# A change to a kernel

A Trainium2 kernel in Tile. Each change is traced through the code before it is run; then its result is given, and at the end why.

## The inputs

From the reference program:

~~~python
kernel_name = 'mk_conv_preact_d4_conv_nhwc192_a2f46e'
~~~

The reference program's inputs, by name, type and shape:

~~~text
x: float32 [8, 56, 56, 192]
L0_conv_p_w: float32 [576, 192]
L0_conv_p_b: float32 [576]
L0_conv_q_w: float32 [576, 192]
L0_conv_q_b: float32 [576]
L0_conv_v_w: float32 [576, 192]
L0_conv_v_b: float32 [576]
L0_conv_o_w: float32 [192, 576]
L0_conv_o_b: float32 [192]
L0_conv_slope: float32 [1, 576]
L0_conv_t1_w0: float32 [32, 1]
L0_conv_t1_b0: float32 [32]
L0_conv_t1_ws: float32 [3, 32, 32]
L0_conv_t1_bs: float32 [3, 32]
L0_conv_t1_wo: float32 [576, 32]
L0_conv_t1_bo: float32 [576]
L0_conv_t2_w0: float32 [32, 1]
L0_conv_t2_b0: float32 [32]
L0_conv_t2_ws: float32 [3, 32, 32]
L0_conv_t2_bs: float32 [3, 32]
L0_conv_t2_wo: float32 [576, 32]
L0_conv_t2_bo: float32 [576]
L1_conv_Wv: float32 [192, 192]
L1_conv_Wa: float32 [192, 486]
L1_conv_ba: float32 [486]
L1_conv_Wp: float32 [192, 192]
L1_conv_bp: float32 [192]
L2_conv_W_uv: float32 [192, 896]
L2_conv_b_uv: float32 [896]
L2_conv_gq_g: float32 [128]
L2_conv_gq_b: float32 [128]
L2_conv_gk_g: float32 [128]
L2_conv_gk_b: float32 [128]
L2_conv_lq_g: float32 [128]
L2_conv_lq_b: float32 [128]
L2_conv_lk_g: float32 [128]
L2_conv_lk_b: float32 [128]
L2_conv_rel_bias: float32 [225]
L2_conv_W_proj: float32 [384, 192]
L2_conv_b_proj: float32 [192]
L3_conv_A: float32 [192, 192]
L3_conv_Bv: float32 [192]
L3_conv_Cv: float32 [192]
L3_conv_Dv: float32 [192]
L3_conv_res_scale: float32 [1]
~~~

## The kernel

This version passes the check below. Parts that the changes do not touch are left out, as marked.

~~~python
from contextlib import ExitStack
import numpy as np
import concourse.bass as bass
import concourse.tile as tile
from concourse import mybir
F32 = mybir.dt.float32
AF = mybir.ActivationFunctionType
ALU = mybir.AluOpType
AX = mybir.AxisListType
PSUM = bass.MemoryType.PSUM
DRAM = bass.MemoryType.DRAM
C = 192
CP = 96
H = 56
HW = H * H
EPS = 1e-5
class Ctx:
    def __init__(self, tc):
        self.tc, self.nc, self.n = tc, tc.nc, 0
    def tile(self, pool, shape, tag, bufs=None):
        self.n += 1
        kw = {} if bufs is None else {"bufs": bufs}
        return pool.tile(list(shape), F32, tag=tag, name=f"{tag}_{self.n}", **kw)
def dma_queue(nc, i):
    return (nc.sync, nc.scalar)[i % 2]
class GroupNorm:
    def __init__(self, cx, es, gmat):
        self.cx = cx
        nc = cx.nc
        pool = es.enter_context(cx.tc.tile_pool(name="gn_c", bufs=1))
        self.g = cx.tile(pool, [CP, CP], "gmat")
        nc.sync.dma_start(self.g, gmat)
        self.eps = cx.tile(pool, [CP, 1], "eps")
        nc.vector.memset(self.eps, EPS)
        self.small = es.enter_context(cx.tc.tile_pool(name="gn_s", bufs=2))
    def __call__(self, xt, psum, tag="gn"):
        cx, nc = self.cx, self.cx.nc
        rstd = cx.tile(self.small, [CP, 2], "rstd")
        nbias = cx.tile(self.small, [CP, 2], "nbias")
        st = cx.tile(self.small, [CP, 2, 7, 6], "st")
        mv = cx.tile(self.small, [CP, 2, 2], "mv")
        for k in range(2):
            for j in range(7):
                nc.vector.bn_stats(st[:, k, j, :], xt[:, k, j * 448 : (j + 1) * 448])
            nc.vector.bn_aggr(mv[:, k, :], st[:, k, :, :].rearrange("p a b -> p (a b)"))
        mean = cx.tile(self.small, [CP, 2], "mean")
        nc.vector.tensor_copy(mean, mv[:, :, 0])
        gm = cx.tile(psum, [CP, 2], tag)
        nc.tensor.matmul(gm, self.g, mean, start=True, stop=True)
        gms = cx.tile(self.small, [CP, 2], "gms")
        nc.vector.tensor_copy(gms, gm)
        dev = cx.tile(self.small, [CP, 2], "dev")
        nc.vector.tensor_tensor(dev, mean, gms, ALU.subtract)
        nc.vector.tensor_tensor(dev, dev, dev, ALU.mult)
        nc.vector.tensor_tensor(dev, dev, mv[:, :, 1], ALU.add)
        gv = cx.tile(psum, [CP, 2], tag)
        nc.tensor.matmul(gv, self.g, dev, start=True, stop=True)
        sd = cx.tile(self.small, [CP, 2], "sd")
        nc.scalar.activation(sd, gv, AF.Sqrt, bias=self.eps)
        nc.vector.reciprocal(rstd, sd)
        nc.vector.scalar_tensor_tensor(nbias, gms, -1.0, rstd, ALU.mult, ALU.mult)
# ... lines 62 to 261 stand in the diff
    v[111] = 0.0
# ... lines 263 to 280 stand in the diff
            f"{t}_w0": i[f"{p}{t}_w0"].reshape(32, 1),
            f"{t}_b0": i[f"{p}{t}_b0"].reshape(32, 1),
# ... lines 283 to 289 stand in the diff
    return bass.AP(ap.tensor, ap.offset, [list(ap.ap[0]), *(list(d) for d in dims)])
def layer1(cx, xin, xout, w, consts):
    tc, nc = cx.tc, cx.nc
    B = len(xin)
    HD, KK, HEADS = 32, 9, 6
    N = 28
    NX = 14
    NG = 8
    NT, NR = 7, 4
    TW = NR * N
    NP = NX * KK
    W1 = H + 1
    HK = HEADS * KK
    scale = 0.25 * HD ** (-0.5)
    with ExitStack() as es:
        gn = GroupNorm(cx, es, consts["gmat"])
        cp = es.enter_context(tc.tile_pool(name="l1c", bufs=1))
        dp = es.enter_context(tc.tile_pool(name="l1d", bufs=3, space=DRAM))
        wv = cx.tile(cp, [CP, 2, C], "wv")
        nc.sync.dma_start(wv, w["Wv"].rearrange("(k p) c -> p k c", p=CP))
        wa = cx.tile(cp, [CP + 1, 2, KK * HK], "wa")
        nc.scalar.dma_start(wa[0:CP], w["Wa"].rearrange("(k p) c -> p k c", p=CP))
        nc.scalar.dma_start(wa[CP : CP + 1, 0], w["ba"])
        wp = cx.tile(cp, [CP, 2, C], "wp")
        nc.sync.dma_start(wp, w["Wp"].rearrange("(k p) c -> p k c", p=CP))
        bp = cx.tile(cp, [CP, 2], "bp")
        nc.scalar.dma_start(bp, w["bp"])
        xcs = [cx.tile(cp, [CP, 2, 2 * NR, N, KK], f"xc{i}") for i in range(2)]
        for xc in xcs:
            nc.vector.memset(xc[:, :, :, 0, :], 0.0)
        pools = [cx.tile(cp, [CP + 1, 2, 2 * NR, N], f"pool{i}") for i in range(2)]
        for pool4 in pools:
            nc.vector.memset(pool4[CP : CP + 1, 0], 4.0)
        bds = [cx.tile(cp, [NP, NG, NX, HK], f"bd{i}") for i in range(2)]
        for bd in bds:
            nc.gpsimd.memset(bd, 0.0)
        xp = es.enter_context(tc.tile_pool(name="l1x", bufs=2))
        wk = es.enter_context(tc.tile_pool(name="l1w", bufs=2))
        ps = es.enter_context(tc.tile_pool(name="l1p", bufs=2, space=PSUM))
        def load(b):
            xt = cx.tile(xp, [CP, 2, HW], "xt")
            for k in range(2):
                nc.sync.dma_start(xt[:, k], xin[b][:, k])
            return xt
        def patches(c):
            b, t0, nt, _ = chunks[c]
            xc, pool4 = xcs[c % 2], pools[c % 2]
            xt, (rstd, nbias) = xts[b], norms[b]
            y0, ny = NR * t0, NR * nt
            if t0 == 0:
                nc.gpsimd.memset(xc[:, :, 0, :, 0:3], 0.0)
            for k in range(2):
                s, o = rstd[:, k : k + 1], nbias[:, k : k + 1]
                v = xt[:, k].rearrange("p (y x) -> p y x", x=H)
                for q in range(KK):
                    i, j = divmod(q, 3)
# ... lines 346 to 348 left out
                    src = v[:, row : row + 2 * (ny - ry) - 1 : 2, x0 : x0 + 2 * (N - rx) - 1 : 2]
                    dst = xc[:, k, ry:ny, rx:, q]
                    if k == 0:
                        nc.scalar.activation(dst, src, AF.Identity, bias=o, scale=s)
                    else:
                        affine(nc.vector, dst, src, s, o)
                acc = pool4[0:CP, k, 0:ny]
                p = [xc[:, k, 0:ny, :, q] for q in (4, 5, 7, 8)]
                nc.gpsimd.tensor_tensor(acc, p[0], p[1], ALU.add)
                nc.gpsimd.tensor_tensor(acc, acc, p[2], ALU.add)
                nc.gpsimd.tensor_tensor(acc, acc, p[3], ALU.add)
        def attention(n):
            c, r0 = place[n]
            pool4 = pools[c % 2]
            pa = cx.tile(ps, [TW, HK, KK], "b")
            for k in range(2):
                nk = CP + 1 - k
                nc.tensor.matmul(
                    pa,
                    pool4[0:nk, k, r0 : r0 + NR, :],
                    wa[0:nk, k, :],
# ... lines 370 to 372 left out
            shape = [TW, HK, KK]
            top = cx.tile(wk, [TW, HK], "top")
            nc.vector.tensor_reduce(top, pa, AX.X, ALU.max)
            at = cx.tile(wk, shape, "at")
            nc.vector.tensor_tensor(at, pa, top.unsqueeze(2).to_broadcast(shape), ALU.subtract)
            nc.scalar.activation(at, at, AF.Exp, scale=scale)
            den = cx.tile(wk, [TW, HK], "den")
            nc.vector.tensor_reduce(den, at, AX.X, ALU.add)
            nc.vector.reciprocal(den, den)
            aq = cx.tile(wk, [TW, KK, HK], "aq")
            nc.vector.tensor_tensor(
                aq.rearrange("n q f -> n f q"), at, den.unsqueeze(2).to_broadcast(shape), ALU.mult
            )
            ad = cx.tile(dp, [TW, KK, HK], "ad")
            nc.sync.dma_start(ad, aq)
            return ad
        def spread(n, ad):
            bd = bds[n % 2]
            av = ad.rearrange("(g x) q f -> x q g f", x=NX)
            for x in range(NX):
                nc.sync.dma_start(bd[x * KK : (x + 1) * KK, :, x, :], av[x])
        def values(n):
            c, r0 = place[n]
            xc = xcs[c % 2]
            v = cx.tile(wk, [NP, NG, C], "v")
            for r in range(NR):
                pv = cx.tile(ps, [NP, 2, C], "v")
                for u in range(2):
                    for k in range(2):
                        nc.tensor.matmul(
                            pv[:, u, :],
                            xc[:, k, r0 + r, u * NX : (u + 1) * NX, :],
# ... lines 405 to 408 left out
                nc.scalar.copy(v[:, 2 * r : 2 * r + 2, :], pv)
            return v
        def attend(n, v, before):
            bd = bds[n % 2]
            now = [cx.tile(ps, [CP, 8, W1], f"y{c}") for c in range(2)]
            for g in range(NG):
                r, half = divmod(g, 2)
                x0 = N * half
                parts = []
                if r:
                    parts.append((now, 2 * r - 1, 0, 3))
                else:
                    parts.append((now, 0, 1, 2))
                    if before is not None:
                        parts.append((before, 7, 0, 1))
                for banks, row, i0, ni in parts:
                    for c in range(2):
                        for j0, nj in ((0, 2), (2, 1)):
                            for u in range(3):
                                h = 3 * c + u
                                rows = slice(u * HD, (u + 1) * HD)
                                nc.tensor.matmul(
                                    sub(banks[c][rows, row, x0 + j0 :], (2, NX), (W1, ni), (1, nj)),
                                    v[:, g, h * HD : (h + 1) * HD],
                                    sub(bd[:, g, 0, h * KK + 3 * i0 + j0 :], (HK, NX), (3, ni), (1, nj)),
                                    start=(g == 0 and banks is now and j0 == 0),
                                    stop=True,
                                    skip_group_check=True,
                                )
            return now
        def fold(xt, t, banks):
            ys = cx.tile(wk, [CP, 2, 8, H], "ys")
            for c in range(2):
                nc.scalar.copy(ys[:, c], banks[c][:, :, 1:])
            for m in range(2):
                pf = cx.tile(ps, [CP, 8 * H], "b")
                for k in range(2):
                    nc.tensor.matmul(
                        pf, wp[:, k, m * CP : (m + 1) * CP], ys[:, k], start=(k == 0), stop=(k == 1)
                    )
                xv = xt[:, m, t * 8 * H : (t + 1) * 8 * H]
                nc.vector.scalar_tensor_tensor(xv, pf, bp[:, m : m + 1], xv, ALU.add, ALU.add)
        def store(b, xt):
# ... lines 452 to 467 left out
        banks = None
        for n, (b, t) in enumerate(strips):
# ... lines 470 to 483 left out
            banks = now
# ... lines 485 to 497 left out
def layer2(cx, xin, xout, w, consts):
    tc, nc = cx.tc, cx.nc
    B = len(xin)
    E, S, WT = 384, 128, 64
    NCH = (HW + 127) // 128
    UNITS = [(4 * u, min(4, NCH - 4 * u)) for u in range((NCH + 3) // 4)]
    with ExitStack() as es:
        gn = GroupNorm(cx, es, consts["gmat"])
        cp = es.enter_context(tc.tile_pool(name="l2c", bufs=1))
        dp = es.enter_context(tc.tile_pool(name="l2d", bufs=1, space=DRAM))
# ... lines 508 to 510 left out
        def load(pool, b):
            xt = cx.tile(pool, [CP, 2, HW], "xt")
            for k in range(2):
                nc.sync.dma_start(xt[:, k], xin[b][:, k])
            return xt
        def normalize(b, xt, xw):
            for k in range(2):
                s, o = norms[:, b, 0, k : k + 1], norms[:, b, 1, k : k + 1]
                for r in range(7):
                    src = xt[:, k, r * 448 : (r + 1) * 448].rearrange("p (i v j) -> p v i j", i=8, j=8)
                    dst = xw[0:CP, k, r * 448 : (r + 1) * 448].rearrange("p (v i j) -> p v i j", i=8, j=8)
                    if r % 2:
                        nc.scalar.activation(dst, src, AF.Identity, bias=o, scale=s)
                    else:
                        affine(nc.vector, dst, src, s, o)
        with ExitStack() as ps1:
            c1 = ps1.enter_context(tc.tile_pool(name="l2c1", bufs=1))
            xp = ps1.enter_context(tc.tile_pool(name="l2x1", bufs=2))
            wk = ps1.enter_context(tc.tile_pool(name="l2w1", bufs=3))
            psa = ps1.enter_context(tc.tile_pool(name="l2a1", bufs=3, space=PSUM))
            psk = ps1.enter_context(tc.tile_pool(name="l2k1", bufs=1, space=PSUM))
# ... lines 532 to 602 left out
        c2 = es.enter_context(tc.tile_pool(name="l2c2", bufs=1))
        psb = es.enter_context(tc.tile_pool(name="l2b", bufs=8, space=PSUM))
# ... lines 605 to 614 left out
        bias = cx.tile(c2, [128, WT], "bias")
# ... lines 616 to 624 left out
        tables = []
        with tc.tile_pool(name="l2t", bufs=1) as tp:
# ... lines 627 to 643 left out
        xp = es.enter_context(tc.tile_pool(name="l2x", bufs=2))
        wp = es.enter_context(tc.tile_pool(name="l2xw", bufs=1))
        wk = es.enter_context(tc.tile_pool(name="l2w", bufs=2))
        n_unit = 0
        xt = load(xp, 0)
# ... lines 649 to 777 left out
def layer3(cx, xin, xout, w, consts):
    tc, nc = cx.tc, cx.nc
    B = len(xin)
    G = 2 if B % 2 == 0 else 1
    NS = G * H + G
    with ExitStack() as es:
        gn = GroupNorm(cx, es, consts["gmat"])
        cp = es.enter_context(tc.tile_pool(name="l3c", bufs=1))
# ... lines 786 to 793 left out
        bv, cv = vec[:, 0, :], vec[:, 1, :]
        xp = es.enter_context(tc.tile_pool(name="l3x", bufs=2))
        hp = es.enter_context(tc.tile_pool(name="l3h", bufs=1))
        wk = es.enter_context(tc.tile_pool(name="l3w", bufs=2))
        psc = es.enter_context(tc.tile_pool(name="l3p", bufs=3, space=PSUM))
        psg = es.enter_context(tc.tile_pool(name="l3g", bufs=2, space=PSUM))
        def load(g):
            xt = cx.tile(xp, [CP, 2, G, HW], "xt")
            for i in range(G):
                for k in range(2):
                    nc.sync.dma_start(xt[:, k, i], xin[g * G + i][:, k])
            return xt
# ... lines 806 to 829 left out
        def step(h, t):
            ps = cx.tile(psc, [CP, 2, NS], "h")
            for m in range(2):
                for k in range(2):
                    nc.tensor.matmul(
                        ps[:, m, :],
                        am[:, k, m * CP : (m + 1) * CP],
                        h[:, k, t - 1, :],
                        start=(k == 0),
                        stop=(k == 1),
                    )
            nc.vector.tensor_tensor(h[:, :, t, :], ps, h[:, :, t, :], ALU.add)
# ... lines 842 to 857 left out
        xt = load(0)
        for g in range(B // G):
            nxt = load(g + 1) if g + 1 < B // G else None
            hh = cx.tile(hp, [CP, 2, H, NS], "hh")
# ... lines 862 to 877 left out
    cx = Ctx(tc)
    B = d["x"].shape[0]
    with ExitStack() as es:
        dp = es.enter_context(tc.tile_pool(name="mid", bufs=1, space=DRAM))
# ... lines 882 to 884 left out
        ims.append([out[b] for b in range(B)])
# ... lines 886 to 892 left out
    B = x.shape[0]
# ... lines 894 to 915 left out
~~~

## The check

Each version is built for the chip and then run in the instruction-level simulator with its race detector on. The run must end, and the outputs must be finite and agree with the reference within bounds. A version can fail by a data race, a semaphore race, a deadlock, NaN or inf, wrong values, a read of memory that it has not written, or a refusal by the build. The simulator fills memory that was never written with NaN and refuses most reads of bytes that still belong to an earlier tile. Tile gives a tile its slot at its first write; tiles of one tag take their slots in the order in which the code first writes them, while other ready work may be reordered; a deadlock over slots is found when the kernel is built. The race detector takes semaphore waits and drains, with what follows from them, as order. Queue order serves between TensorE's matmuls and transposes, except in the row-tile case below; on another engine it does not order a compute instruction's write after an earlier compute instruction's read, whatever the distance. It also counts as data races, when nothing orders them, two engines on one PSUM bank and 32-partition quadrant, reads included; two matmuls from different row tiles of one tiling mode into one bank and quadrant; and two Pool instructions in which different Q7 cores both read or both write the same 16 partitions, the cores being counted from each operand's start partition. A wait on an engine's compute instruction covers its earlier compute instructions. Most reads of SBUF or PSUM bytes last written under another tensor's name are refused, padding included.

## Change 1, to the kernel above

~~~diff
--- before.py
+++ after.py
@@ -62,200 +62,470 @@
         return rstd, nbias
 def affine(eng, out, in_, scale, bias):
     eng.tensor_scalar(out, in_, scale, bias, ALU.mult, ALU.add)
+CA, CB = 128, 64
+HH, HQ = H // 2, HW // 2
+def image_dma(queue, dram, xa, xb, store=False):
+    parts = [(xa[0:CP], dram[:, 0]), (xa[CP:CA], dram[0 : CA - CP, 1])]
+    for h in range(2):
+        parts.append((xb[h * CB : (h + 1) * CB], dram[CA - CP :, 1, h * HQ : (h + 1) * HQ]))
+    for s, d in parts:
+        if store:
+            queue.dma_start(d, s)
+        else:
+            queue.dma_start(s, d)
+def sub(ap, *dims):
+    return bass.AP(ap.tensor, ap.offset, [list(ap.ap[0]), *(list(d) for d in dims)])
+class GroupNormSplit:
+    def __init__(self, cx, es, gmat):
+        self.cx = cx
+        nc = cx.nc
+        pool = es.enter_context(cx.tc.tile_pool(name="gs_c", bufs=1))
+        self.g = cx.tile(pool, [128, 2, 2, 128], "gmat")
+        nc.sync.dma_start(self.g, gmat)
+        self.eps = cx.tile(pool, [128, 1], "eps")
+        nc.vector.memset(self.eps, EPS)
+        self.small = es.enter_context(cx.tc.tile_pool(name="gs_s", bufs=2))
+    def spread(self, psum, tag, v):
+        nc = self.cx.nc
+        ps = self.cx.tile(psum, [128, 2], tag)
+        for m in range(2):
+            for k in range(2):
+                nc.tensor.matmul(
+                    ps[:, m : m + 1], self.g[:, k, m, :], v[:, k : k + 1], start=(k == 0), stop=(k == 1)
+                )
+        return ps
+    def __call__(self, xa, xb, psum, tag):
+        cx, nc = self.cx, self.cx.nc
+        mv = cx.tile(self.small, [128, 2, 2], "mv")
+        for k, (x, n) in enumerate(((xa, 7), (xb, 4))):
+            st = cx.tile(self.small, [128, n, 6], f"st{k}")
+            w = x.shape[-1] // n
+            for j in range(n):
+                nc.vector.bn_stats(st[:, j, :], x[:, j * w : (j + 1) * w])
+            nc.vector.bn_aggr(mv[:, k, :], st.rearrange("p a b -> p (a b)"))
+        mean = cx.tile(self.small, [128, 2], "mean")
+        nc.vector.tensor_copy(mean, mv[:, :, 0])
+        gms = cx.tile(self.small, [128, 2], "gms")
+        nc.vector.tensor_copy(gms, self.spread(psum, tag, mean))
+        dev = cx.tile(self.small, [128, 2], "dev")
+        nc.vector.tensor_tensor(dev, mean, gms, ALU.subtract)
+        nc.vector.tensor_tensor(dev, dev, dev, ALU.mult)
+        nc.vector.tensor_tensor(dev, dev, mv[:, :, 1], ALU.add)
+        sd = cx.tile(self.small, [128, 2], "sd")
+        nc.scalar.activation(sd, self.spread(psum, tag, dev), AF.Sqrt, bias=self.eps)
+        rstd = cx.tile(self.small, [128, 2], "rstd")
+        nc.vector.reciprocal(rstd, sd)
+        nbias = cx.tile(self.small, [128, 2], "nbias")
+        nc.vector.scalar_tensor_tensor(nbias, gms, -1.0, rstd, ALU.mult, ALU.mult)
+        return rstd, nbias
 def layer0(cx, xin, xout, w, consts):
     tc, nc = cx.tc, cx.nc
     B = len(xin)
-    D1, NDC = 576, 6
+    NS, DS = 9, 64
+    NC = 5
     NP = 112
+    T2, T1 = slice(0, H), slice(64, 64 + H)
     with ExitStack() as es:
-        gn = GroupNorm(cx, es, consts["gmat"])
+        gn = GroupNormSplit(cx, es, w["gmat"])
         cp = es.enter_context(tc.tile_pool(name="l0c", bufs=1))
         dp = es.enter_context(tc.tile_pool(name="l0d", bufs=1, space=DRAM))
-        ident = cx.tile(cp, [H, H], "ident")
-        nc.sync.dma_start(ident, consts["ident"][0:H, 0:H])
-        toep = []
+        np_ = es.enter_context(tc.tile_pool(name="l0n", bufs=2))
+        tp = es.enter_context(tc.tile_pool(name="l0t", bufs=2))
+        wk = es.enter_context(tc.tile_pool(name="l0w", bufs=2))
+        ps1 = es.enter_context(tc.tile_pool(name="l0a", bufs=4, space=PSUM))
+        ps2 = es.enter_context(tc.tile_pool(name="l0b", bufs=2, space=PSUM))
+        def load_raw(b):
+            xa, xb = cx.tile(np_, [CA, HW], "xa"), cx.tile(np_, [128, HQ], "xb")
+            image_dma(nc.sync, xin[b], xa, xb)
+            return xa, xb
+        first = load_raw(0)
+        ident = cx.tile(cp, [128, 128], "ident")
+        nc.sync.dma_start(ident, consts["ident"])
+        wqv = [cx.tile(cp, [128, 9, 128], f"wqv{k}") for k in range(2)]
+        wp = [cx.tile(cp, [128, NC, 128], f"wp{k}") for k in range(2)]
+        for k in range(2):
+            nc.scalar.dma_start(wqv[k], w[f"w_qv{k}"])
+        bqv = cx.tile(cp, [128, 9], "bqv")
+        nc.scalar.dma_start(bqv, w["b_qv"])
+        eds = []
         with ExitStack() as pes:
             pp = pes.enter_context(tc.tile_pool(name="l0p", bufs=1))
-            pps = pes.enter_context(tc.tile_pool(name="l0pp", bufs=2, space=PSUM))
             rpe = cx.tile(pp, [32, NP], "rpe")
             nc.sync.dma_start(rpe, consts["rpe"])
-            sl = cx.tile(pp, [CP, NDC], "sl")
+            sl = cx.tile(pp, [DS, NS], "sl")
             nc.sync.dma_start(sl, w["slope"])
             nc.vector.tensor_scalar(sl, sl, 0.0, 1.0, ALU.max, ALU.min)
             nc.vector.tensor_scalar(sl, sl, 1.0 - 0.95, 0.95, ALU.mult, ALU.add)
-            decay = cx.tile(pp, [CP, NDC, NP], "decay")
+            decay = cx.tile(pp, [DS, NP, NS], "decay")
             nc.vector.memset(decay, 1.0)
-            nc.vector.tensor_copy(decay[:, :, 56], sl)
-            nc.vector.tensor_copy(decay[:, :, 54], sl)
+            nc.vector.tensor_copy(decay[:, 56, :], sl)
+            nc.vector.tensor_copy(decay[:, 54, :], sl)
             n = 1
             while n < 55:
                 m = min(n, 55 - n)
-                for dc in range(NDC):
-                    by = decay[:, dc, 55 + n : 56 + n]
-                    nc.vector.tensor_scalar(
-                        decay[:, dc, 56 + n : 56 + n + m], decay[:, dc, 56 : 56 + m], by, None, ALU.mult
-                    )
-                    nc.vector.tensor_scalar(
-                        decay[:, dc, 55 - n - m : 55 - n], decay[:, dc, 55 - m : 55], by, None, ALU.mult
-                    )
+                by = decay[:, 55 + n : 56 + n, :].to_broadcast([DS, m, NS])
+                nc.vector.tensor_tensor(
+                    decay[:, 56 + n : 56 + n + m, :], decay[:, 56 : 56 + m, :], by, ALU.mult
+                )
+                nc.vector.tensor_tensor(
+                    decay[:, 55 - n - m : 55 - n, :], decay[:, 55 - m : 55, :], by, ALU.mult
+                )
                 n += m
             for t in (1, 2):
-                w0 = cx.tile(pp, [32, 1], f"w0{t}")
-                b0 = cx.tile(pp, [32, 1], f"b0{t}")
-                ws = cx.tile(pp, [32, 3, 32], f"ws{t}")
-                bs = cx.tile(pp, [32, 3], f"bs{t}")
-                wo = cx.tile(pp, [32, D1], f"wo{t}")
-                bo = cx.tile(pp, [CP, NDC], f"bo{t}")
+                w0 = cx.tile(pp, [32, 1], "mw0")
+                b0 = cx.tile(pp, [32, 1], "mb0")
+                ws = cx.tile(pp, [32, 3, 32], "mws")
+                bs = cx.tile(pp, [32, 3], "mbs")
+                wo = cx.tile(pp, [32, NS * DS], "mwo")
+                bo = cx.tile(pp, [DS, NS], "mbo")
                 for i, (dst, name) in enumerate(
                     ((w0, "w0"), (b0, "b0"), (ws, "ws"), (bs, "bs"), (wo, "wo"), (bo, "bo"))
                 ):
                     dma_queue(nc, i).dma_start(dst, w[f"t{t}_{name}"])
-                hh = cx.tile(pp, [32, NP], f"h{t}", bufs=2)
+                hh = cx.tile(pp, [32, NP], "mh", bufs=2)
                 affine(nc.vector, hh, rpe, w0, b0)
                 nc.vector.tensor_scalar(hh, hh, 0.0, None, ALU.max)
                 for i in range(3):
-                    ps = cx.tile(pps, [32, NP], "mlp")
+                    ps = cx.tile(ps1, [32, NP], "b")
                     nc.tensor.matmul(ps, ws[:, i, :], hh, start=True, stop=True)
-                    hh = cx.tile(pp, [32, NP], f"h{t}", bufs=2)
+                    hh = cx.tile(pp, [32, NP], "mh", bufs=2)
                     nc.vector.tensor_scalar(hh, ps, bs[:, i : i + 1], 0.0, ALU.add, ALU.max)
-                e = cx.tile(pp, [CP, NDC, NP], f"e{t}")
-                for dc in range(NDC):
-                    ps = cx.tile(pps, [CP, NP], "mlpo")
-                    nc.tensor.matmul(ps, wo[:, dc * CP : (dc + 1) * CP], hh, start=True, stop=True)
+                e = cx.tile(pp, [DS, NS, NP], f"e{t}")
+                for s in range(NS):
+                    ps = cx.tile(ps1, [DS, NP], "b")
+                    nc.tensor.matmul(ps, wo[:, s * DS : (s + 1) * DS], hh, start=True, stop=True)
                     nc.vector.scalar_tensor_tensor(
-                        e[:, dc, :], ps, bo[:, dc : dc + 1], decay[:, dc, :], ALU.add, ALU.mult
+                        e[:, s, :], ps, bo[:, s : s + 1], decay[:, :, s], ALU.add, ALU.mult
                     )
-                ed = cx.tile(dp, [CP, NDC, NP], f"ed{t}")
-                nc.sync.dma_start(ed, e)
-                tx = cx.tile(dp, [H, NDC, CP, H], f"tx{t}")
-                for j in range(H):
-                    dma_queue(nc, j).dma_start(
-                        tx[j], ed[:, :, 55 - j : 111 - j].rearrange("p k i -> k p i")
+                ed = cx.tile(dp, [NS * DS + 1, NP], f"ed{t}")
+                nc.sync.dma_start(ed[0 : NS * DS].rearrange("(s d) o -> d s o", d=DS), e)
+                nc.sync.dma_start(ed[NS * DS :], e[0:1, 0, :])
+                eds.append(ed)
+        xp = es.enter_context(tc.tile_pool(name="l0x", bufs=1))
+        tables = [cx.tile(dp, [2, H, DS, H], f"tt{s}") for s in range(NS)]
+        for k in range(2):
+            nc.scalar.dma_start(wp[k], w[f"w_p{k}"])
+        bp = cx.tile(cp, [128, NC], "bp")
+        nc.scalar.dma_start(bp, w["b_p"])
+        wo = cx.tile(cp, [128, NC, C], "wo")
+        nc.scalar.dma_start(wo, w["w_o"])
+        bo = cx.tile(cp, [128, 2], "bo")
+        nc.scalar.dma_start(bo, w["b_o"])
+        qv = cx.tile(cp, [128, H, 120], "qv")
+        nc.vector.memset(qv[:, :, H:64], 0.0)
+        qq = cx.tile(cp, [120, DS, H], "qq")
+        for _ in range(4):
+            z = cx.tile(ps1, [128, 512], "b")
+            nc.vector.memset(z, 0.0)
+        def normalize(xa, xb):
+            rstd, nbias = gn(xa, xb, ps1, "b")
+            for k, x in enumerate((xa, xb)):
+                affine(nc.vector, x, x, rstd[:, k : k + 1], nbias[:, k : k + 1])
+        def toeplitz(b, s):
+            tt = cx.tile(tp, [120, DS, H], "tt")
+            if b:
+                for r, rows in enumerate((T2, T1)):
+                    nc.sync.dma_start(tt[rows], tables[s][r])
+                return tt
+            n = DS // 4
+            for u in range(4):
+                st = cx.tile(wk, [120, n, NP], "st", bufs=1)
+                for r, rows in enumerate((T2, T1)):
+                    ed = eds[1 - r]
+                    at = ed.offset + (s * DS + u * n) * NP
+                    src = bass.AP(ed.tensor, at, [[1, H], [1, n * NP]])
+                    nc.sync.dma_start(st[rows].rearrange("p d o -> p (d o)"), src)
+                    nc.gpsimd.tensor_copy(tt[rows, u * n : (u + 1) * n, :], st[rows, :, 0:H])
+            for r, rows in enumerate((T2, T1)):
+                nc.sync.dma_start(tables[s][r], tt[rows])
+            return tt
+        def project(xn, c, g):
+            n = 7 * H
+            sqv = []
+            tail = c == NC - 1
+            def gates(m):
+                j = 2 * c + m
+                ps = cx.tile(ps2, [128, 2, 512], "c")
+                for h in range(2):
+                    at = h * HQ + g * n
+                    nc.tensor.matmul(
+                        ps[:, h, 0:n], wqv[0][:, j, :], xn[0][:, at : at + n], start=True, stop=False
                     )
-                toep.append(tx)
-        wqv = cx.tile(cp, [CP + 1, 2, NDC, C], "wqv")
-        nc.sync.dma_start(wqv[0:CP], w["w_qv"].rearrange("(k p) c d -> p k c d", p=CP))
-        nc.scalar.dma_start(wqv[CP : CP + 1, 0], w["b_qv"])
-        wp = cx.tile(cp, [CP, 2, D1], "wp")
-        nc.sync.dma_start(wp, w["w_p"].rearrange("(k p) d -> p k d", p=CP))
-        bp = cx.tile(cp, [CP, NDC], "bp")
-        nc.scalar.dma_start(bp, w["b_p"])
-        wo = cx.tile(cp, [CP, NDC, C], "wo")
-        nc.scalar.dma_start(wo, w["w_o"].rearrange("(k p) c -> p k c", p=CP))
-        bo = cx.tile(cp, [CP, 2], "bo")
-        nc.scalar.dma_start(bo, w["b_o"])
-        xs = cx.tile(cp, [CP + 1, 2, H, 120], "xs")
-        nc.vector.memset(xs[:, :, :, H:64], 0.0)
-        nc.vector.memset(xs[CP : CP + 1, 0, :, 0:H], 1.0)
-        nc.vector.memset(xs[CP : CP + 1, 0, :, 64:120], 1.0)
-        lt = cx.tile(cp, [120, CP, H], "lt")
-        rt = cx.tile(cp, [120, CP, H], "rt")
-        nc.gpsimd.memset(lt[32:64], 0.0)
-        nc.gpsimd.memset(rt[32:64], 0.0)
-        ot = cx.tile(cp, [H, H, CP], "ot")
-        xp = es.enter_context(tc.tile_pool(name="l0x", bufs=2))
-        wk = es.enter_context(tc.tile_pool(name="l0w", bufs=2))
-        psa = es.enter_context(tc.tile_pool(name="l0a", bufs=2, space=PSUM))
-        psb = es.enter_context(tc.tile_pool(name="l0b", bufs=4, space=PSUM))
-        def load(b):
-            xt = cx.tile(xp, [CP, 2, HW], "xt")
+                for h in range(2):
+                    rows = slice(h * CB, (h + 1) * CB)
+                    nc.tensor.matmul(
+                        ps[:, h, 0:n], wqv[1][rows, j, :], xn[1][rows, g * n : (g + 1) * n],
+                        start=False, stop=True,
+                    )
+                if tail:
+                    for i, name in enumerate("qv"):
+                        t = cx.tile(wk, [128, 2, n], f"s{name}")
+                        rows = slice(i * DS, (i + 1) * DS)
+                        nc.scalar.activation(
+                            t[0:DS], ps[rows, :, 0:n], AF.Silu, bias=bqv[rows, j : j + 1]
+                        )
+                        sqv.append(t[0:DS])
+                else:
+                    t = cx.tile(wk, [128, 2, n], "sq" if m == 0 else "sv")
+                    nc.scalar.activation(t, ps[:, :, 0:n], AF.Silu, bias=bqv[:, j : j + 1])
+                    sqv.append(t)
+                if len(sqv) == 2:
+                    multiply()
+            def multiply():
+                rows = slice(0, DS if tail else 128)
+                nc.vector.tensor_tensor(
+                    sub(qv[rows, 7 * g :, 64 + H - 1 :], (HH * 120, 2), (120, 7), (-1, H)),
+                    *(t.rearrange("p u (h w) -> p u h w", w=H) for t in sqv), ALU.mult,
+                )
+                for u in range(2):
+                    eng = nc.vector if g == 3 and u else nc.gpsimd
+                    eng.tensor_tensor(
+                        sub(qv[rows, :, H - 1 - 7 * g - HH * u :], (120, H), (-1, 7)),
+                        *(t[:, u].rearrange("p (h w) -> p w h", w=H) for t in sqv), ALU.mult,
+                    )
+            return [lambda m=m: gates(m) for m in range(1 if tail else 2)]
+        def turn(s, k, ps=None):
+            e = s % 2 * DS
+            ps = cx.tile(ps1, [120, DS, 8], "b") if ps is None else ps
+            for i in range(8):
+                nc.tensor.transpose(
+                    ps[:, :, i], qv[e : e + DS, 8 * k + i, :], ident[e : e + DS, e : e + DS]
+                )
+            return lambda: keep(k, ps)
+        def keep(k, ps):
+            dst = qq[:, :, 8 * k : 8 * k + 8]
+            if k % 2:
+                nc.scalar.copy(dst, ps)
+            else:
+                nc.vector.tensor_copy(dst, ps)
+        def ahead(s):
+            ps = cx.tile(ps2, [128, 2, 512], "c")
             for k in range(2):
-                nc.sync.dma_start(xt[:, k], xin[b][:, k])
-            return xt
-        def normalize(xt):
-            rstd, nbias = gn(xt, psb, "b")
-            for k in range(2):
-                v = xt[:, k].rearrange("p (h w) -> p h w", w=H)
-                s, o = rstd[:, k : k + 1], nbias[:, k : k + 1]
-                affine(nc.vector, xs[0:CP, k, :, 64:120], v, s, o)
-                nc.scalar.activation(
-                    xs[0:CP, k, :, 0:H].rearrange("p w h -> p h w"), v, AF.Identity, bias=o, scale=s
+                kept.append(turn(s, k, ps[0:120, k].rearrange("p (d i) -> p d i", i=8)))
+        def convolve(s, tt, ot, between):
+            tail = s == NS - 1
+            for r in range(2 if tail else 1):
+                banks = [cx.tile(ps1, [128, 8, H], "b") for _ in range(4)]
+                def product(rows, k, v, u, first):
+                    d = (r * 32 if tail else u * 32) + 8 * k + v
+                    a, b = (qq, tt) if rows is T2 else (tt, qq)
+                    nc.tensor.matmul(
+                        banks[k][u * 64 : u * 64 + H, v, :], a[rows, d, :], b[rows, d, :],
+                        start=(first and v == 0), stop=True, skip_group_check=True,
+                    )
+                for i, (k2, k1) in enumerate(((0, 2), (1, 3), (2, 0), (3, 1))):
+                    if i == 2:
+                        for f in between[r]:
+                            f()
+                    for v in range(8):
+                        for u in range(1 if tail else 2):
+                            product(T2, k2, v, u, i < 2)
+                            product(T1, k1, v, u, i < 2)
+                for k in (2, 0, 3, 1):
+                    if tail:
+                        dst = ot[0:H, :, r * 32 + 8 * k : r * 32 + 8 * k + 8]
+                        src = banks[k][0:H].rearrange("p d h -> p h d")
+                    else:
+                        d0 = s % 4 * 32 + 8 * k
+                        dst, src = ot[:, d0 : d0 + 8, :], banks[k][0:120]
+                    if k % 2:
+                        nc.scalar.copy(dst, src)
+                    else:
+                        nc.vector.tensor_copy(dst, src)
+        def add(m, j, x, ps):
+            if j == 0:
+                nc.vector.scalar_tensor_tensor(x, ps, bo[:, m : m + 1], x, ALU.add, ALU.add)
+            else:
+                nc.vector.tensor_tensor(x, ps, x, ALU.add)
+        def post(j, xn, ot, acc):
+            n = 4 * H
+            def gate(g):
+                pss = [cx.tile(ps2, [128, 2, 512], "c") for _ in range(2)]
+                for u in range(2):
+                    for h in range(2):
+                        at = h * HQ + g * n
+                        nc.tensor.matmul(
+                            pss[u][:, h, 0:n], wp[0][:, 2 * j + u, :], xn[0][:, at : at + n],
+                            start=True, stop=False,
+                        )
+                for u in range(2):
+                    for h in range(2):
+                        rows = slice(h * CB, (h + 1) * CB)
+                        nc.tensor.matmul(
+                            pss[u][:, h, 0:n], wp[1][rows, 2 * j + u, :],
+                            xn[1][rows, g * n : (g + 1) * n], start=False, stop=True,
+                        )
+                sps = []
+                for u in range(2):
+                    sp = cx.tile(wk, [128, 2, n], f"sp{u}")
+                    nc.scalar.activation(
+                        sp, pss[u][:, :, 0:n], AF.Silu, bias=bp[:, 2 * j + u : 2 * j + u + 1]
+                    )
+                    sps.append(sp)
+                pt = cx.tile(ps2, [128, 2, 512], "c")
+                for h in range(2):
+                    for i in range(4):
+                        nc.tensor.transpose(
+                            pt[:, h, i * 120 : (i + 1) * 120],
+                            ot[:, :, h * HH + 4 * g + i],
+                            ident[0:120, 0:120],
+                        )
+                pos = []
+                for u in range(2):
+                    po = cx.tile(wk, [128, 2, 4, H], f"po{u}")
+                    src = pt[:, :, 0:480].rearrange("p h (i c) -> p h i c", c=120)
+                    nc.vector.tensor_tensor(
+                        po, sps[u].rearrange("p h (i c) -> p h i c", c=H),
+                        src[:, :, :, u * 64 : u * 64 + H], ALU.mult,
+                    )
+                    pos.append(po.rearrange("p h i c -> p h (i c)"))
+                return pos
+            def out(g, pos):
+                pa = cx.tile(ps1, [128, 2, n], "b")
+                for u in range(2):
+                    nc.tensor.matmul(
+                        pa, wo[:, 2 * j + u, 0:CA], pos[u], start=(u == 0), stop=(u == 1)
+                    )
+                pb = cx.tile(ps1, [128, n], "b")
+                for u in range(2):
+                    for h in range(2):
+                        nc.tensor.matmul(
+                            pb[h * CB : (h + 1) * CB], wo[:, 2 * j + u, CA:], pos[u][:, h, :],
+                            start=(u == 0), stop=(u == 1), skip_group_check=True,
+                        )
+                xv = acc[0].rearrange("p (h c) -> p h c", h=2)[:, :, g * n : (g + 1) * n]
+                add(0, j, xv, pa)
+                add(1, j, acc[1][:, g * n : (g + 1) * n], pb)
+            state = {}
+            def step(g):
+                state[g] = gate(g)
+                if g:
+                    out(g - 1, state.pop(g - 1))
+                if g == 6:
+                    out(g, state.pop(g))
+            return [lambda g=g: step(g) for g in range(7)]
+        def post_tail(xn, ot, acc):
+            n = 7 * H
+            sides = [slice(p * DS, (p + 1) * DS) for p in range(2)]
+            def rows(x, r0, p):
+                return x.rearrange("p (i two w) -> p i two w", two=2, w=H)[:, r0 : r0 + 7, p, :]
+            def step(g):
+                ps = cx.tile(ps2, [128, 2, 512], "c")
+                for h in range(2):
+                    for p in range(2):
+                        nc.tensor.matmul(
+                            ps[sides[p], h, 0:n], wp[0][:, NC - 1, 0:DS],
+                            rows(xn[0], h * 14 + g * 7, p),
+                            start=True, stop=False, skip_group_check=True,
+                        )
+                for p in range(2):
+                    for h in range(2):
+                        nc.tensor.matmul(
+                            ps[sides[p], h, 0:n], wp[1][sides[h], NC - 1, 0:DS],
+                            rows(xn[1][sides[h]], g * 7, p),
+                            start=False, stop=True, skip_group_check=True,
+                        )
+                sp = cx.tile(wk, [128, 2, n], "sq")
+                nc.scalar.activation(sp, ps[:, :, 0:n], AF.Silu, bias=bp[:, NC - 1 : NC])
+                pt = cx.tile(ps2, [128, 2, 512], "c")
+                for h in range(2):
+                    for i in range(7):
+                        r = h * HH + g * 14 + 2 * i
+                        nc.tensor.transpose(
+                            pt[:, h, i * H : (i + 1) * H],
+                            ot[0:H, r : r + 2, :].rearrange("p i d -> p (i d)"),
+                            ident[0:H, 0:H],
+                        )
+                po = cx.tile(wk, [128, 2, n], "sv")
+                nc.vector.tensor_tensor(po, sp, pt[:, :, 0:n], ALU.mult)
+                for h in range(2):
+                    pas = [cx.tile(ps1, [128, n], "b") for _ in range(2)]
+                    for p in range(2):
+                        nc.tensor.matmul(
+                            pas[p], wo[sides[p], NC - 1, 0:CA], po[sides[p], h, :], start=True, stop=True
+                        )
+                    for p in range(2):
+                        add(0, NC - 1, rows(acc[0], h * 14 + g * 7, p), pas[p].rearrange("p (i w) -> p i w", w=H))
+                pbs = [cx.tile(ps1, [128, n], "b") for _ in range(2)]
+                for h in range(2):
+                    for p in range(2):
+                        nc.tensor.matmul(
+                            pbs[p][sides[h]], wo[sides[p], NC - 1, CA:], po[sides[p], h, :],
+                            start=True, stop=True, skip_group_check=True,
+                        )
+                for p in range(2):
+                    add(1, NC - 1, rows(acc[1], g * 7, p), pbs[p].rearrange("p (i w) -> p i w", w=H))
+            return [lambda g=g: step(g) for g in range(2)]
+        def merge(a, b):
+            n = max(len(a), len(b))
+            for i in range(n):
+                for x in (a, b):
+                    for f in x[i * len(x) // n : (i + 1) * len(x) // n]:
+                        f()
+        def new_acc(b):
+            acc = cx.tile(xp, [CA, HW], "acca"), cx.tile(xp, [128, HQ], "accb")
+            image_dma(nc.sync, xin[b], *acc)
+            return acc
+        es.enter_context(tc.manual_schedule(engines={mybir.EngineType.PE}))
+        xn = first
+        normalize(*xn)
+        tt = toeplitz(0, 0)
+        for g in range(4):
+            merge(project(xn, 0, g), [])
+        fill, after, nxt, kept = [], None, None, []
+        for b in range(B):
+            acc = None
+            for s in range(NS):
+                even, end = s % 2 == 0, s == NS - 1
+                last = b == B - 1
+                for f in kept:
+                    f()
+                hold = 2 if end and last else 0
+                merge(
+                    [lambda k=k: turn(s, k)() for k in range(len(kept), 7)], fill[: len(fill) - hold]
                 )
-        def load_toeplitz(dc):
-            nc.sync.dma_start(lt[0:H], toep[1][:, dc])
-            nc.sync.dma_start(rt[64:120], toep[0][:, dc])
-        def qv(dc, g):
-            ps = cx.tile(psa, [120, 2, 512], "qv")
-            for u in range(4):
-                i = 4 * g + u
-                for k in range(2):
-                    nk = CP + 1 - k
-                    nc.tensor.matmul(
-                        ps[:, u // 2, (u % 2) * C : (u % 2 + 1) * C],
-                        xs[0:nk, k, i, :],
-                        wqv[0:nk, k, dc, :],
-                        start=(k == 0),
-                        stop=(k == 1),
-                    )
-            sq = cx.tile(wk, [120, 2, 2, 2, CP], "sq")
-            nc.scalar.activation(
-                sq.rearrange("p a b c d -> p a (b c d)"), ps[:, :, 0 : 2 * C], AF.Silu
-            )
-            sv = sq.rearrange("p a b c d -> p (a b) c d")
-            for eng, dst, r in ((nc.vector, rt, 0), (nc.gpsimd, lt, 64)):
-                eng.tensor_tensor(
-                    dst[r : r + H, :, 4 * g : 4 * g + 4].rearrange("p d i -> p i d"),
-                    sv[r : r + H, :, 0, :],
-                    sv[r : r + H, :, 1, :],
-                    ALU.mult,
-                )
-        def convolve():
-            for g in range(12):
-                ps = cx.tile(psb, [H, 8, H], "b")
-                for u in range(8):
-                    d = 8 * g + u
-                    nc.tensor.matmul(ps[:, u, :], lt[:, d, :], rt[:, d, :], start=True, stop=True)
-                dst = ot[:, :, 8 * g : 8 * g + 8].rearrange("p w d -> p d w")
-                if g % 3 == 2:
-                    nc.scalar.copy(dst, ps)
+                fill, kept = fill[len(fill) - hold :], []
+                if after is not None:
+                    image_dma(nc.sync, xout[b - 1], *after, store=True)
+                    after = None
+                if s == 0:
+                    acc = new_acc(b)
+                    if not last:
+                        nxt = load_raw(b + 1)
+                if s == 5 and not last:
+                    normalize(*nxt)
+                if not (end and last):
+                    t_next = toeplitz(b + end, (s + 1) % NS)
+                if s % 4 == 0:
+                    ot = cx.tile(cp, [H, H, DS] if end else [120, 128, H], "ot")
+                if end and last:
+                    between = [fill[0:1], fill[1:2]]
+                elif even and not end:
+                    between = [[lambda: ahead(s + 1)]]
                 else:
-                    nc.vector.tensor_copy(dst, ps)
-        def post(xt, dc, g):
-            pt = cx.tile(psb, [CP, 8, H], "b")
-            for u in range(8):
-                nc.tensor.transpose(pt[:, u, :], ot[:, 8 * g + u, :], ident)
-            pp = cx.tile(psb, [CP, 8, H], "b")
-            for k in range(2):
-                nc.tensor.matmul(
-                    pp,
-                    wp[:, k, dc * CP : (dc + 1) * CP],
-                    xs[0:CP, k, 8 * g : 8 * g + 8, 0:H],
-                    start=(k == 0),
-                    stop=(k == 1),
-                )
-            sp = cx.tile(wk, [CP, 8, H], "sp")
-            nc.scalar.activation(sp, pp, AF.Silu, bias=bp[:, dc : dc + 1])
-            po = cx.tile(wk, [CP, 8, H], "po")
-            nc.vector.tensor_tensor(po, sp, pt, ALU.mult)
-            for m in range(2):
-                py = cx.tile(psb, [CP, 8, H], "b")
-                nc.tensor.matmul(py, wo[:, dc, m * CP : (m + 1) * CP], po, start=True, stop=True)
-                xv = xt[:, m].rearrange("p (h w) -> p w h", w=H)[:, 8 * g : 8 * g + 8, :]
-                if dc == 0:
-                    nc.vector.scalar_tensor_tensor(xv, py, bo[:, m : m + 1], xv, ALU.add, ALU.add)
-                else:
-                    nc.vector.tensor_tensor(xv, py, xv, ALU.add)
-        xt = load(0)
-        for b in range(B):
-            normalize(xt)
-            nxt = load(b + 1) if b + 1 < B else None
-            for dc in range(NDC):
-                load_toeplitz(dc)
-                for g in range(14):
-                    qv(dc, g)
-                    if dc and g % 2:
-                        post(xt, dc - 1, g // 2)
-                convolve()
-            for g in range(7):
-                post(xt, NDC - 1, g)
-            for k in range(2):
-                nc.scalar.dma_start(xout[b][:, k], xt[:, k])
-            xt = nxt
+                    c = 0 if end else s // 2 + 1
+                    steps = [f for g in range(4) for f in project(nxt if end else xn, c, g)]
+                    n = 2 if end else 1
+                    merge(steps[:-n], [])
+                    between = [[f] for f in steps[-n:]]
+                convolve(s, tt, ot, between)
+                fill = post(s // 4, xn, ot, acc) if s in (3, 7) else []
+                tt = t_next
+            fill, after = post_tail(xn, ot, acc), acc
+            xn = nxt
+        merge(fill, [])
+        image_dma(nc.sync, xout[B - 1], *after, store=True)
 def gn_matrix():
     g = np.zeros((CP, CP), np.float32)
     for i in range(0, CP, 6):
         g[i : i + 6, i : i + 6] = 1.0 / 6.0
     return g
+def gn_matrix_split():
+    group = np.arange(C) // 6
+    of = np.stack([group[:CA], np.tile(group[CA:], 2)])
+    g = (of[:, :, None, None] == of[None, None]).astype(np.float32)
+    g *= np.array([1 / 6, 1 / 12], np.float32)[:, None, None, None]
+    return g.transpose(1, 0, 2, 3)
 def rpe_row():
     k = np.arange(112)
     v = np.where(k < 55, -(k + 1.0), k - 55.0)
@@ -263,18 +533,37 @@
     return np.broadcast_to(v.astype(np.float32), (32, 112)).copy()
 def lay_l0(i):
     p = "L0_conv_"
+    q, v = i[p + "q_w"].T, i[p + "v_w"].T
+    cols = []
+    for c in range(4):
+        cols += [(q, range(128 * c, 128 * c + 128)), (v, range(128 * c, 128 * c + 128))]
+    qv = np.stack(
+        [a[:, list(r)] for a, r in cols] + [np.concatenate([q[:, 512:], v[:, 512:]], axis=1)], axis=1
+    )
+    bq, bv = i[p + "q_b"], i[p + "v_b"]
+    bqv = np.stack(
+        [(bq if n % 2 == 0 else bv)[list(r)] for n, (_, r) in enumerate(cols)]
+        + [np.concatenate([bq[512:], bv[512:]])],
+        axis=1,
+    )
+    sub, d = np.divmod(np.arange(128), 32)
+    order = [256 * j + 64 * sub + 32 * u + d for j in range(2) for u in range(2)]
+    order.append(512 + np.arange(128) % 64)
+    pw, ow = i[p + "p_w"].T, i[p + "o_w"].T
+    wp = np.stack([pw[:, o] for o in order], axis=1)
+    twice = lambda a: np.concatenate([a[CA:], a[CA:]])
+    bo = i[p + "o_b"]
     out = {
-        "w_qv": np.concatenate(
-            [i[p + "q_w"].T.reshape(C, 6, CP), i[p + "v_w"].T.reshape(C, 6, CP)], axis=2
-        ),
-        "b_qv": np.concatenate(
-            [i[p + "q_b"].reshape(1, 6, CP), i[p + "v_b"].reshape(1, 6, CP)], axis=2
-        ),
-        "w_p": i[p + "p_w"].T,
-        "b_p": i[p + "p_b"].reshape(6, CP).T,
-        "w_o": i[p + "o_w"].T,
-        "b_o": i[p + "o_b"].reshape(2, CP).T,
-        "slope": i[p + "slope"].reshape(6, CP).T,
+        "w_qv0": qv[:CA],
+        "w_qv1": twice(qv),
+        "b_qv": bqv,
+        "w_p0": wp[:CA],
+        "w_p1": twice(wp),
+        "b_p": np.stack([i[p + "p_b"][o] for o in order], axis=1),
+        "w_o": np.stack([ow[o] for o in order], axis=1),
+        "b_o": np.stack([bo[:CA], np.tile(bo[CA:], 2)], axis=1),
+        "slope": i[p + "slope"].reshape(9, 64).T,
+        "gmat": gn_matrix_split(),
     }
     for t in ("t1", "t2"):
         out |= {
@@ -283,7 +572,7 @@
             f"{t}_ws": i[f"{p}{t}_ws"].transpose(2, 0, 1),
             f"{t}_bs": i[f"{p}{t}_bs"].T,
             f"{t}_wo": i[f"{p}{t}_wo"].T,
-            f"{t}_bo": i[f"{p}{t}_bo"].reshape(6, CP).T,
+            f"{t}_bo": i[f"{p}{t}_bo"].reshape(9, 64).T,
         }
     return {n: np.ascontiguousarray(a) for n, a in out.items()}
 def sub(ap, *dims):
~~~

### Trace

1. Hunks in order.
 - New helper `image_dma`, a second definition of `sub`, and class `GroupNormSplit` (pools gs_c, gs_s; matrix [128,2,2,128]).
 - `layer0` is rewritten. Pools are l0c, l0n, l0t, l0w, l0x and l0p, plus PSUM pools l0a (bufs=4, tag "b") and l0b (bufs=2, tag "c", [128,2,512]). DRAM tiles are `ed{t}` and `tt{s}`. PE is put under `tc.manual_schedule`.
 - `gn_matrix_split` is added, and `lay_l0` gets new weight layouts.
 - `t_bo` becomes reshape(9, 64).

2. PSUM space. Tag "b" holds at most 512 fp32 per partition, which is one bank: [120,64,8]=512, [128,8,56]=448, [128,2,224]=448. Four slots make 4 banks. Tag "c" is 2 banks × 2 = 4. The total is 8 of 8.

3. SBUF in bytes per partition, padded to 32.
 - l0c: 512 + 9216 + 5120 + 64 + 32 + 3840 + 32 + 26880 (qv) + 14336 (qq) + 28672 (ot) = 88704.
 - gs_c 2080 and gs_s about 1024.
 - l0n: 2·(12544+6272) = 37632. l0t: 28672.
 - l0w: 7168 (st, bufs=1) + 12544 (sq, sv) + 14336 (sp, po) = 34048.
 - l0x: 18816.
 - The sum is 210976 against about 208 KiB, so about 1,800 remain. The l0p tables (about 16 KiB) are closed before l0x opens and are smaller than it.

4. Group norm. `spread` runs for each column m two K=128 matmuls, with start at k=0. The start for m=1 clears the bank's bits after column 0 is complete, and nothing adds to column 0 again. Channels 128..191 sit twice in `xb`, one half image each. The weights 1/6 and 1/12 give the mean of 6 channels from 12 half rows. `st0` uses 7 chunks of 448 and `st1` 4 of 392, which cover 3136 and 1568. Correct.

5. Toeplitz source. Does the hand-built AP [[1,56],[1,1792]] run past `ed`? For s=8, u=3 the start is (512+48)·112 = 62720 and the last element is 62720+55+1791 = 64566. `ed` has 577·112 = 64624 elements, and the extra row is written by `nc.sync.dma_start(ed[NS * DS :], e[0:1, 0, :])`. Only `st[rows, :, 0:H]` is used, so the index reaches 55+55 = 110 within a row. In bounds and written.

6. Pool cores. `nc.gpsimd.tensor_copy(tt[rows...], st[rows...])` starts at 0 or at 64. Do other Pool instructions take those same partitions from another start? Those in `multiply` use `qv`, `sq` and `sv`, always from partition 0. `tt` and `st` upper rows always start at 64. Core assignment over any one buffer is therefore constant, but the rule goes by partitions, not bytes: the copies from 64 and `multiply` from 0 put different cores on partitions 64..119, so they need an order, which is not traced here.

7. Indices of `multiply`. The Vector write starts at column 119 with step −1 over 56, giving columns 119..64 of rows 7g..7g+6 and those plus 28. The Pool write starts at column 55−7g−28u and steps −1 over 7; for g=3, u=1 it starts at 6 and ends at 0. Columns 56..63 come from `nc.vector.memset(qv[:, :, H:64], 0.0)`. So `turn` reads 120 written columns. In the tail chunk both inputs are moved to partition 0 by ScalarE, so the Vector operands share a quadrant.

8. Row tiles. In `gates` the K=64 matmuls with rows h·64 go into `ps[:, h]`, and each h is its own bank. In `post_tail`, `wp[1][sides[h]]` writes bank h, while `pas[p]` and `pbs[p]` are separate tiles. `turn` and `ahead` use one e per tile. No two row tiles meet in one bank. In `pb`, the two h halves lie in different quadrants, so the starts do not disturb each other.

9. Slots of tag "b" in the last image at s=8. `between = [fill[0:1], fill[1:2]]` holds post steps 5 and 6, whose `out` takes `pa` and `pb` from ps1. At `i == 2` the four banks are first-written (i=0 writes banks 0 and 2, i=1 writes 1 and 3) and not finished; i=2 and i=3 finish them. The step for `pa` thus needs a slot that only later matmuls free. If PE is strictly bound to code order, this is a cycle. What `tc.manual_schedule` binds is in no printed line, and without a strict binding the ready i=2 matmuls go first. It stands as a possible deadlock.

10. The other `between` lists, `ahead` and `gates`, take only tag "c" in PSUM. A kept "c" tile is evacuated at the top of the next s before any other step. No similar question arises there.

11. `convolve` at s=0. `banks = [cx.tile(ps1, [128, 8, H], "b") for _ in range(4)]` makes new tiles. Each product writes `banks[k][u * 64 : u * 64 + H, v, :]`, which is partitions 0..55 for u=0 and 64..119 for u=1. Four products per v and bank cover all 8 v. Partitions 56..63 get no write under these tiles' names.

12. Could a 56-row matmul fill 56..63 itself? By the Trainium skill's PSUM page, on the inactive partitions of a written quadrant the bit is set and the data is left untouched. So these partitions keep the earlier contents.

13. What reads them? For s=0, `dst, src = ot[:, d0 : d0 + 8, :], banks[k][0:120]`, copied whole by VectorE (k even) or ScalarE (k odd). The read spans partitions 0..119, including 56..63.

14. Who last wrote those bytes? The loop `z = cx.tile(ps1, [128, 512], "b")` with memset zeroes all four slots, so they are finite. Afterwards group-norm tiles and `turn` tiles [120,64,8] use the same slots; `turn` writes all 120 partitions. The bytes therefore belong to `z` or to a `turn` tile, never to `banks`. The stated check refuses most reads of bytes last written under another tensor's name, padding included. The zeroing removes NaN but does not change the owner.

15. Does the value matter? `ot` rows 56..63 go through the transpose against `ident` into columns 56..63 of `pt`, and `po` takes only `u * 64 : u * 64 + H`. The values are dropped. The refusal concerns the read itself, so that does not close it. The tail branch reads `banks[k][0:H]` and is clean; s=0..7 are not.

16. Weighing. The read of `banks[k][0:120]` occurs on every schedule, at the first convolution of the first image. The slot cycle of step 9 would be met earlier, at build, but hangs on how strictly `manual_schedule` binds PE, which the printed lines do not settle. Indices, space and row tiles closed. The forecast is a refused read of an earlier tile's PSUM bytes on partitions 56..63, with the slot deadlock as second candidate.

Verdict before the run: it reads memory that it has not written, or goes out of bounds (chance of passing: 22 in 100).

### Result

The version deadlocked.

~~~text
DeadlockException: Deadlock detected!
Tile b_2885_23251 (needed by I-23252, InstMatmult from kernel.py::386) is waiting for a slot of tag 'b' of pool 'l0a' (bufs=4); all of that tag's slots are held by b_2874_23188, b_2875_23189, b_2876_23190, b_2877_23191.
If the tiles on a line above must be live at the same time, raise bufs= for their tag or give some of them another tag.
  line 1200, in kernel: with tile.TileContext(nc) as tc:
~~~

## Trying a fix

Step 9 found this. The slots named are the four `banks`; seven tiles, `b_2878` to `b_2884` by the counter, are those of one `gate`, so `b_2885` is `pa` in `out(4)`, run by the held step 5. Deciding fact: the PE order binds.

~~~diff
--- before.py
+++ after.py
@@ -481,9 +481,6 @@
                 for f in kept:
                     f()
-                hold = 2 if end and last else 0
-                merge(
-                    [lambda k=k: turn(s, k)() for k in range(len(kept), 7)], fill[: len(fill) - hold]
-                )
-                fill, kept = fill[len(fill) - hold :], []
+                merge([lambda k=k: turn(s, k)() for k in range(len(kept), 7)], fill)
+                fill, kept = [], []
                 if after is not None:
                     image_dma(nc.sync, xout[b - 1], *after, store=True)
@@ -500,5 +497,5 @@
                     ot = cx.tile(cp, [H, H, DS] if end else [120, 128, H], "ot")
                 if end and last:
-                    between = [fill[0:1], fill[1:2]]
+                    between = [[], []]
                 elif even and not end:
                     between = [[lambda: ahead(s + 1)]]
~~~

All seven post steps now run before the last `convolve`, as in earlier images, so no "b" tile is asked for while four `banks` are open. This also removes a second cycle: step 6 read the old `ot` after the new one's first copies, and "ot" has one slot. Space is unchanged. The main risk is the read of `banks[k][0:120]`, whose partitions 56..63 were written only under earlier names, which the deadlock may have hidden. Chance of passing: 50 in 100.

The patched version failed with a data race.

~~~text
PsumBankConflict: PSUM bank conflict (core 0): PE WRITE(b_155_543) and the earlier PE WRITE(b_155_543) both use PSUM bank 0, partitions 0-31, and nothing orders them: the earlier instruction is PE instruction #150 and engine PE is only synchronized with PE instructions through #120. PSUM collision: two Tensor Engine matmuls from different row tiles (stationary operands at SBUF partitions 64 and 0, tiling mode 64x64) write the same PSUM bank quadrant (partitions 0-55 and 0-55) without ordering. The PE array runs different row tiles of one tiling mode concurrently; on trn2 this is NRT error 1004 (PSUM_COLLISION) at 4 or more fp32 columns per matmul and silently wrong sums at 1-2 columns. Order the two with a semaphore wait, or put them on different banks. (neuron-cc's scheduler fences such pairs, in a pass concourse does not run; Tile serializes the accesses to each PSUM bank.)
[cut]
~~~

### A second try, on top of the first

The deadlock is gone and a race it hid shows. The output is cut, but both writes are to `b_155`: stationary operands start at partitions 64 and 0, both outputs on partitions 0-55. That is `product` in `convolve`. `banks[0]` takes T2, row tile 0, at i=0 and T1, row tile 64, at i=2; the other three mix likewise. Step 8 passed over this. The earlier write is PE instruction #150, while PE is synchronized only through #120, and Tile leaves these two matmuls to queue order. A repair that keeps both row tiles in one bank needs a wait or an explicit drain between i=1 and i=2: here a Vector read of each bank's written rows waits on the first half and holds back the second. Other printed row-tile pairs use separate banks. Steps 13 and 14's read of partitions 56..63 comes later, so those rows get written under the tiles' own names.

~~~diff
--- before.py
+++ after.py
@@ -307,4 +307,6 @@
             for r in range(2 if tail else 1):
                 banks = [cx.tile(ps1, [128, 8, H], "b") for _ in range(4)]
+                for bank in banks:
+                    nc.vector.memset(bank[32:64], 0.0)
                 def product(rows, k, v, u, first):
                     d = (r * 32 if tail else u * 32) + 8 * k + v
@@ -316,4 +318,9 @@
                 for i, (k2, k1) in enumerate(((0, 2), (1, 3), (2, 0), (3, 1))):
                     if i == 2:
+                        mark = cx.tile(wk, [128, 4, 8], "mark")
+                        for k in range(4):
+                            for u in range(1 if tail else 2):
+                                half = slice(u * 64, u * 64 + H)
+                                nc.vector.tensor_copy(mark[half, k, :], banks[k][half, :, 0])
                         for f in between[r]:
                             f()
~~~

Each copy waits for the first row tile's matmuls in its bank half, and the second row tile's matmuls must wait for that copy, so both quadrant pairs are ordered. Each copy reads written bytes only. `mark` costs 256 bytes of the about 1,800 left. The memset comes before the matmuls that overwrite partitions 32..55, and it owns 56..63. The risk is that Tile drops a wait it deems implied, or a further fault in this long change. Chance of passing: 66 in 100.

The patched version passed the check.

The run confirms that the deadlock and the race are gone; nothing was run on a chip. The names `b_2878` to `b_2884` in the first try are wrong: the counter runs over all tags, and those seven tiles of `gate` have the tags `c`, `sp0`, `sp1`, `po0` and `po1`, so none of them holds a "b" slot. The message gives no list index for `b_155`. The first write at `i` = 2 is T2's into `banks[2]`, so that bank, written by T1 first, is likelier than `banks[0]`. Given up are post steps 5 and 6 inside the last `convolve` and free queueing between the two halves of the `i` loop in every `convolve`. The memset was not tested alone; copying `0:H` and `64:120`, with `ot`'s gap rows zeroed, is another place to mend.

## Why change 1 failed

Two rules decide the case. By the message, a tile needs a free slot of its tag. `tc.manual_schedule` keeps PE in code order, which the message and the first patch bear out, so the inserted matmul cannot let the ready `i` = 2 and 3 matmuls pass. Before the change `convolve` opened one "b" tile per group, completed and copied it, and nothing was inserted between its writes; PE had no manual order.

The second rule is the one for row tiles. Queue order serves between matmuls except across row tiles, and Tile adds no wait directly between two matmuls that write one tile, so different row tiles of one tiling mode on one bank and quadrant need a semaphore wait or an explicit drain between them; the passing patch gets it through VectorE. The old `convolve` was safe because one matmul per channel contracted all 120 rows of `lt` and `rt`, both Toeplitz products together. The change split it into two products with operands at partitions 0 and 64 that add up in one bank.

On a chip. The build stops while the instructions are being ordered, so no program exists and nothing reaches a chip.

The trace in hindsight. Step 9 found the cycle but left it open: "What `tc.manual_schedule` binds is in no printed line". `es.enter_context(tc.manual_schedule(engines={mybir.EngineType.PE}))` names PE, and work placed by hand at `if i == 2` suggests that PE keeps code order. Step 16 then ranked a simulator read above a fault that would come earlier, at build.

Step 8's "No two row tiles meet in one bank" is false, and the second run flagged it. The pairs `((0, 2), (1, 3), (2, 0), (3, 1))` had to be followed bank by bank: each bank gets T2 in one half of the loop and T1 in the other. Step 8 checked `gates`, `post_tail`, `turn` and `ahead`, but not `product`.

Step 7 gives the write for `g` = 3, `u` = 1 to Pool; `eng = nc.vector if g == 3 and u else nc.gpsimd` gives it to VectorE, with the same columns.

The fault that was forecast, partitions 56..63 read through `banks[k][0:120]`, was never tested: the first run stopped at build, the second at the race, and the patched version writes those rows first.

To carry over. When an engine is put under a manual order and work is inserted between the writes that fill a set of tiles, count the slots of each tag the inserted work takes while that set is live. If the set holds every slot of a tag from which inserted work on that engine takes a new tile, and only later writes of that engine let it be released, then while the manual order stays that inserted work must use another tag, have more slots, or run before the set is opened or after its last write. When a contraction is split over row tiles, list for each bank and quadrant which row tiles write it, over the whole loop; where two of one tiling mode do, look for a wait or an explicit drain between them, since queue order does not serve.
